# Embedding lookup, three-layer pairwise feature interaction, and a dense head

A Trainium2 kernel in raw Bass, and a series of changes to it. Each change is traced through the code, then its result is given.

The kernel takes 1024 samples in eight batch tiles of 128. For each tile the Pool queue gathers up to 32 embedding rows per sample into `emb`, while some fields of the first two tiles are picked by one-hot matmuls instead. The embeddings are saved to `x0_rows` in HBM and read back in shifted layouts into `x0rep` and `lay` and in plain rows into `squares`. In each phase (tile, layer, side) the vector engine, joined by the Pool engine in layers 1 and 2, multiplies a layer's state by `x0rep` slots into the rings `z` and `z_pool`, the tensor engine accumulates the weighted products in one of three `acc` banks, and the scalar engine helps to refill `xk` for the next layer; a small dense network then makes each tile's output. Explicit semaphores order the engines and the DMA queues.

## The inputs

The reference program's inputs, by name, type and shape:

~~~text
dense_ctx: float32 [1024, 16]
ids: int32 [1024, 32]
tbl_0: float32 [1000, 16]
tbl_1: float32 [1250, 16]
tbl_2: float32 [1000, 16]
tbl_3: float32 [125000, 16]
tbl_4: float32 [1250, 16]
tbl_5: float32 [125000, 16]
tbl_6: float32 [1000, 16]
tbl_7: float32 [1250, 16]
tbl_8: float32 [1250, 16]
tbl_9: float32 [125000, 16]
tbl_10: float32 [12500, 16]
tbl_11: float32 [12500, 16]
tbl_12: float32 [125000, 16]
tbl_13: float32 [1250, 16]
tbl_14: float32 [125000, 16]
tbl_15: float32 [125000, 16]
tbl_16: float32 [12500, 16]
tbl_17: float32 [1250, 16]
tbl_18: float32 [1000, 16]
tbl_19: float32 [12500, 16]
tbl_20: float32 [12500, 16]
tbl_21: float32 [1250, 16]
tbl_22: float32 [1000, 16]
tbl_23: float32 [1250, 16]
tbl_24: float32 [1000, 16]
tbl_25: float32 [1250, 16]
tbl_26: float32 [1000, 16]
tbl_27: float32 [1250, 16]
tbl_28: float32 [12500, 16]
tbl_29: float32 [1250, 16]
tbl_30: float32 [1000, 16]
tbl_31: float32 [1250, 16]
W_top1: float32 [208, 512]
b_top1: float32 [512]
W_top2: float32 [512, 256]
b_top2: float32 [256]
W_top3: float32 [256, 1]
L0_rec_W0: float32 [32, 32, 64]
L0_rec_W1: float32 [32, 64, 64]
L0_rec_W2: float32 [32, 64, 64]
~~~

## The kernel

This version passes the check below. Parts that the changes do not touch are left out, as marked.

~~~python
from contextlib import ExitStack
import numpy as np
import concourse.bass as bass
from concourse import mybir
F32 = mybir.dt.float32
I32 = mybir.dt.int32
BF16 = mybir.dt.bfloat16
ALU = mybir.AluOpType
ACT = mybir.ActivationFunctionType
AX_X = mybir.AxisListType.X
B, M, D = 1024, 32, 16
H = 64
P = 128
NT = B // P
SIDES, BLOCKS, ROWS = 2, 2, 32
COLS = ROWS * D
WIDE = BLOCKS * COLS
TILES = M * H // P
TILES0 = 16 * M // P
F1, F2 = 512, 256
NCTX = 16
PARTS = 3
K3 = H + NCTX
A, Bs = 0, 1
QUADS, Q = 4, 32
SLOTS = M // QUADS
TURNS = 2
V, W, X = range(3)
ROTATIONS = np.array([[1, 2, 3, 4], [6, 9, 11, 14], [12, 13, 15, 16]])
GROUPS = 16
PER_GROUP = P // GROUPS
X_ROWS = M + M // 2
PITCH = B * D + 1088
E_SHIFT = (2, 3)
LAYER0 = ((0, 0, 0), (1, 0, 1), (2, 1, 2), (3, 1, 1))
LAYER0_FIRST = ((0, 0, 0), (2, 1, 2), (1, 0, 1), (3, 1, 1))
X0_GROUPS = 3
WRAP = SLOTS
PHASES = [(0, 0, A), (0, 1, A), (0, 0, Bs), (0, 2, A), (0, 1, Bs)]
for _i in range(NT):
    PHASES += [(_i, 2, A)] if _i > 0 else []
    PHASES += [(_i + 1, 0, A)] if _i + 1 < NT else []
    PHASES += [(_i, 2, Bs)]
    if _i + 1 < NT:
        PHASES += [(_i + 1, 0, Bs), (_i + 1, 1, A), (_i + 1, 1, Bs)]
NUMBER = {ph: n for n, ph in enumerate(PHASES)}
def pool_share(i, layer, side):
    if layer == 0:
        return 0
    if i == 0:
        return 4
    if i == NT - 1 or (i == NT - 2 and layer == 2):
        return 5
    return {(1, A): 4, (1, Bs): 4, (2, A): 3, (2, Bs): 2}[layer, side]
POOL_AT = {0: (), 2: (5, 10), 3: (4, 8, 11), 4: (3, 6, 9, 11), 5: (2, 4, 6, 8, 10)}
LATE_AT = (5, 7, 9, 11)
def tile_of(turn, slot):
    return turn * SLOTS + slot % 2 * (SLOTS // 2) + slot // 2
def steps_of(i, layer, side):
    if layer == 0:
        return [("dve", tile, bank, sb) for tile, bank, sb in (LAYER0_FIRST if (i, side) == (0, A) else LAYER0)]
    share = pool_share(i, layer, side)
    dve = [("dve", tile_of(turn, s), turn, s) for turn in range(TURNS)
           for s in range(SLOTS - share if turn == 0 else SLOTS)]
    pool = [("pool", tile_of(0, s), 0, s) for s in range(SLOTS - share, SLOTS)]
    out = []
    for k, step in enumerate(dve):
        at = POOL_AT[share] if (i, layer) != (0, 1) or side else LATE_AT
        while pool and at[share - len(pool)] == k:
            out.append(pool.pop(0))
        out.append(step)
    return out
STEPS = [steps_of(*ph) for ph in PHASES]
STEP_ENDS = np.cumsum([len(s) for s in STEPS]).tolist()
DVE_STEPS = [(n, k) for n, s in enumerate(STEPS) for k, step in enumerate(s) if step[0] == "dve"]
POOL_STEPS = [(n, k) for n, s in enumerate(STEPS) for k, step in enumerate(s) if step[0] == "pool"]
DVE_COUNT = {nk: c + 1 for c, nk in enumerate(DVE_STEPS)}
POOL_COUNT = {nk: c + 1 for c, nk in enumerate(POOL_STEPS)}
def step_count(n, k):
    return STEP_ENDS[n] - len(STEPS[n]) + k + 1
def last_use(n, bank):
    return max(DVE_COUNT[n, k] for k, step in enumerate(STEPS[n]) if step[0] == "dve" and step[2] == bank)
def slot_users(i, side, slot, who, count):
    return max([count[n, k] for layer in (1, 2) for n in [NUMBER[i, layer, side]]
                for k, step in enumerate(STEPS[n]) if step[0] == who and step[3] == slot], default=0)
RING, POOL_RING, ACCS, OUTS = 6, 4, 3, 2
IN_PHASE = {(0, 1, A): 4, (0, 2, A): 6, (0, 1, Bs): 6, (0, 2, Bs): 6, (1, 1, A): 5, (1, 1, Bs): 5}
EARLY = 20
def later_gathers():
    queue = [(j, m) for j in range(2, NT) for m in range(M)]
    out = {}
    at = 0
    for i, layer, side in PHASES:
        count = {0: 0, 1: (M - EARLY) // 2, 2: EARLY // 2}[layer]
        count = IN_PHASE.get((i, layer, side), 0 if i == 0 else count)
        out[i, layer, side] = queue[at:at + count]
        at += count
    return out
LATER = later_gathers()
SUM_ROWS = [(layer, side) for layer in range(3) for side in range(SIDES)]
LAST_IN3 = Bs * BLOCKS * ROWS
SUMS = {}
for _n, _ph in enumerate(PHASES[:-1]):
    SUMS.setdefault(next(m for m in range(_n + 1, len(PHASES)) if PHASES[m][1]), []).append(_ph)
def sums_after(n, k):
    at = {1: (8,), 2: (7, 9)}[len(SUMS[n])] if n in SUMS else ()
    return [SUMS[n][at.index(k)]] if k in at else []
SUMMED = [ph for n in sorted(SUMS) for ph in SUMS[n]] + [PHASES[-1]]
H1_AT, H2_AT, Y_AT = (1, Bs, 12), (2, A, 6), (2, A, 13)
PICKED = (((0, 2), (6, 24)), ((18, 22, 26, 30),), ((4, 8), (1,)), ((7, 17, 27),), ((13, 21, 29),), ((23, 25), (31,)))
PICKS = [(0, g) for g in range(6)] + [(1, g) for g in range(4)]
LINES, PER_LINE = 125, (8, 10)
MOST = max(PER_LINE)
WHOLE = 1.5 * 2 ** 23
SPREAD_AT = (0, 1, 2, 3, 0, 1, 4, 4, 4, 4)
ACC_AT = (0, 1, 2, 0, 1, 2, 1, 2, 1, 2)
HOTS = 3
PICKED_EVEN = 3
def earlier_user(banks, q):
    return max([k + 1 for k in range(q) if banks[k] == banks[q]], default=0)
ALL_PICKED = sorted(m for group in PICKED for run in group for m in run)
GATHERED = [[m for m in range(M) if m not in [t for j, g in PICKS if j == i for run in PICKED[g] for t in run]]
            for i in range(NT)]
FIRST_GATHERS = [[m for m in GATHERED[0] if m % 2 == odd] for odd in range(2)]
FIRST_SAVES = 4
W0_LOADS = 12
LOADED_BY_ACT = (0, 2, 18, 22, 4, 8, 7, 13, 23, 25)
N_TOP_LOADS = 6
TURNED = ((0, 0, A),)
def build(nc, ids, ctx_t, tables, sel, ident, w0a, w0b, w0d, w1, w2, wt1, bt1, wt2, bt2, wt3, out):
    with ExitStack() as stack:
        def sb(name, shape, dt=F32):
            return stack.enter_context(nc.sbuf_tensor(name, shape, dt))
        def sem(name):
            return stack.enter_context(nc.semaphore(name))
# ... lines 136 to 144 left out
        idx = sb("idx", [P, NT, M], I32)
        emb = sb("emb", [P, 2, M, D])
        x0rep = sb("x0rep", [P, X0_GROUPS, SLOTS, WIDE])
        lay = sb("lay", [P, SIDES, len(E_SHIFT), WIDE])
        squares = sb("squares", [P, SIDES, WIDE])
        xk_copy = sb("xk_copy", [P, SIDES, WIDE])
        z = sb("z", [P, RING, WIDE])
        z_pool = sb("z_pool", [P, POOL_RING, WIDE])
        quotient = sb("quotient", [P, len(PER_LINE), M])
        line = sb("line", [P, 2, len(PER_LINE), M], BF16)
# ... lines 155 to 169 left out
        y_last = sb("y_last", [1, P])
        flat = x0rep[:, X0_GROUPS - 1].rearrange("p s c -> p (s c)")
        lines_end = len(ALL_PICKED) * MOST * D
        lines = flat[0:LINES, 0:lines_end].rearrange("p (t c) -> p t c", c=MOST * D)
# ... lines 174 to 176 left out
        def per_line(m):
            return tables[m].shape[0] // LINES
        def of_group(g):
            group = [m for run in PICKED[g] for m in run]
            n = per_line(group[0])
            return group, len(group), n, PER_LINE.index(n)
        w0a_sb, w0b_sb = [z[:, n, 0:TILES0 * H].rearrange("p (t k) -> p t k", t=TILES0) for n in range(2)]
        xk = stack.enter_context(nc.psum_tensor("xk", [P, TURNS, WIDE], F32))
        acc = stack.enter_context(nc.psum_tensor("acc", [P, ACCS, COLS], F32))
        top = stack.enter_context(nc.psum_tensor("top", [P, COLS], F32))
        def spread_bank(q):
            k = SPREAD_AT[q]
            return xk[:, k // 2, k % 2 * COLS:(k % 2 + 1) * COLS] if k < 4 else top
        w0ab_in = sem("w0ab_in")
        w0_summed = sem("w0_summed")
        w0_twice_in = sem("w0_twice_in")
        w1_wrap_in = sem("w1_wrap_in")
        w2_wrap_in = sem("w2_wrap_in")
        w0_in = sem("w0_in")
        w1_in = sem("w1_in")
        w2_in = sem("w2_in")
        top_in = sem("top_in")
        idx_first_in = sem("idx_first_in")
        idx_second_in = sem("idx_second_in")
        idx_in = sem("idx_in")
        gathered_first = [sem(f"gathered_first{g}") for g in range(len(FIRST_GATHERS))]
        gathered = [sem(f"gathered{e}") for e in range(2)]
        saved_first = sem("saved_first")
        x0_saved = [sem(f"x0_saved{e}") for e in range(2)]
        counted = sem("counted")
        constants = sem("constants")
        quotients = sem("quotients")
        lines_known = sem("lines_known")
        rests_known = sem("rests_known")
        lines_in = [sem(f"lines_in{g}") for g in range(len(PICKED))]
        spread = sem("spread")
        hot = sem("hot")
        masked = sem("masked")
        picked = sem("picked")
        cleared_out = sem("cleared_out")
        picked_out = sem("picked_out")
        w0d_in = sem("w0d_in")
        ctx_in = sem("ctx_in")
        lay_in = [[sem(f"lay_in{side}_{n}") for n in range(len(E_SHIFT))] for side in range(SIDES)]
        rows_turned = sem("rows_turned")
        rows_copied = sem("rows_copied")
        rows_in = [sem(f"rows_in{side}") for side in range(SIDES)]
        x0_in = [[sem(f"x0_in{g}_{s}") for s in range(SLOTS)] for g in range(X0_GROUPS)]
        squares_ready = sem("squares_ready")
        xk_copied = sem("xk_copied")
# ... lines 227 to 251 left out
        x0_rows = nc.dram_tensor("x0_rows", (X_ROWS, PITCH), F32)
        w0_twice = nc.dram_tensor("w0_twice", (P // M, 2, M * TILES0 * H), F32).ap()
        w1_wrap = nc.dram_tensor("w1_wrap", (P, WRAP, H), F32)
        w2_wrap = nc.dram_tensor("w2_wrap", (P, WRAP, H), F32)
        block = stack.enter_context(nc.Block())
        def lays_before(i, side):
            return sum((j, 0, side) not in TURNED for j in range(i + 1))
        def copied_before(n):
            return sum(PHASES[m][1] < 2 for m in range(n + 1))
        def load_w0(queue, lo, hi):
            here_by = [0 * ROTATIONS[V], 0 * ROTATIONS[W], ROTATIONS[V], 0 * ROTATIONS[X]]
            there_by = [ROTATIONS[V], ROTATIONS[W], ROTATIONS[W], ROTATIONS[X]]
            for t, q in [divmod(n, P // M) for n in range(lo, hi)]:
                shift = int(there_by[t][q] - here_by[t][q])
                r = (shift - 1) // 2
                first = 0 if shift % 2 == 0 else 1
                start = int(first - here_by[t][q]) % M
                rows = w0_twice[q].rearrange("n (r t k) -> (n r) t k", r=M, t=TILES0)[start:start + M, t, :]
                tiles = w0_sb[r::PER_GROUP, 0:TILES0:TILES0 - 1, :] if shift % 2 == 0 else w0_sb[r::PER_GROUP, 1:3, :]
                queue.dma_start(tiles, rows.rearrange("(g e) k -> g e k", e=2)).then_inc(w0_in, 16)
        def make_wrap(queue, wrap, src, done):
            for at, t in ((0, TILES - WRAP // 2), (WRAP // 2, 0)):
                queue.dma_start(bass.AP(wrap, at * H, [[WRAP * H, P], [1, WRAP // 2 * H]]),
                                src[:, t:t + WRAP // 2, :].rearrange("p t k -> p (t k)")).then_inc(done, 16)
        def load_lines(queue, by_act, g):
            for m in of_group(g)[0]:
                if (m in LOADED_BY_ACT) == by_act:
                    queue.dma_start(lines[:, ALL_PICKED.index(m), 0:per_line(m) * D],
                                    tables[m].rearrange("(p j) d -> p (j d)", p=LINES)).then_inc(lines_in[g], 16)
        @block.sync
        def _(sp):
            sp.dma_start(idx[:, 0, :], ids[0:P, :]).then_inc(idx_first_in, 16)
            load_lines(sp, False, 0)
            for dst, src in ((w0a_sb, w0a), (w0b_sb, w0b)):
                sp.dma_start(dst, src).then_inc(w0ab_in, 16)
            sp.dma_start(idx[:, 1, :], ids[P:2 * P, :]).then_inc(idx_second_in, 16)
            load_lines(sp, False, 1)
            sp.wait_ge(w0_summed, 2)
            for n in range(2):
                sp.dma_start(w0_twice[:, n, :].rearrange("q (r t k) -> q r t k", r=M, t=TILES0), w0a_sb).then_inc(w0_twice_in, 16)
            for g in range(2, len(PICKED)):
                load_lines(sp, False, g)
            make_wrap(sp, w1_wrap, w1, w1_wrap_in)
            sp.dma_start(idx[:, 2:NT, :], ids[2 * P:B, :].rearrange("(t p) m -> p t m", p=P)).then_inc(idx_in, 16)
            def save_x0(i, lo, hi, row, done):
                dst = bass.AP(x0_rows, row * PITCH + i * P * D, [[D, P], [PITCH, hi - lo], [1, D]])
                sp.dma_start(dst, emb[:, i % 2, lo:hi, :]).then_inc(done, 16)
            def columns(i, side):
                return (i * SIDES + side) * WIDE
            def load_lay(i, side, n):
                src = bass.AP(x0_rows, E_SHIFT[n] * PITCH + columns(i, side),
                              [[2 * PITCH, GROUPS], [2 * PITCH, PER_GROUP], [1, WIDE]])
                sp.dma_start(lay[:, side, n, :], src).then_inc(lay_in[side][n], 16)
            def load_rows(i, side):
                if i == 0:
                    sp.wait_ge(cleared, 1)
                sp.dma_start(squares[0:M, side, :],
                             bass.AP(x0_rows, columns(i, side), [[PITCH, M], [1, WIDE]])).then_inc(rows_in[side], 16)
            def load_x0(i, side, slot):
                g = (i * SIDES + side) % X0_GROUPS
                src = bass.AP(x0_rows, slot * PITCH + columns(i, side),
                              [[2 * PITCH, GROUPS], [0, PER_GROUP], [1, WIDE]])
                sp.dma_start(x0rep[:, g, slot, :], src).then_inc(x0_in[g][slot], 16)
            def load_side(i, side):
                if i > 0:
                    sp.wait_ge(step_done, STEP_ENDS[NUMBER[i - 1, 0, side]])
                load_rows(i, side)
                load_lay(i, side, 0)
                if i > 0:
                    load_lay(i, side, 1)
                for slot in range(SLOTS):
                    bi, bs = divmod(i * SIDES + side - X0_GROUPS, SIDES)
                    if bi >= 0:
                        sp.wait_ge(z_ready, slot_users(bi, bs, slot, "dve", DVE_COUNT))
                        used = slot_users(bi, bs, slot, "pool", POOL_COUNT)
                        if used:
                            sp.wait_ge(z_pool_ready, used)
                    load_x0(i, side, slot)
                    if slot == 1 and i == 0:
                        load_lay(i, side, 1)
            def save_first(odd):
                sp.wait_ge(gathered_first[odd], 16 * len(FIRST_GATHERS[odd]))
                sp.wait_ge(picked_out, PICKED_EVEN if odd == 0 else len(PICKED))
                for lo, hi, row in ((0, M, odd), (0, X_ROWS - M, M + odd)):
                    dst = bass.AP(x0_rows, row * PITCH, [[D, P], [2 * PITCH, (hi - lo) // 2], [1, D]])
                    sp.dma_start(dst, emb[:, 0, lo + odd:hi:2, :]).then_inc(saved_first, 16)
            save_first(0)
            sp.wait_ge(w0_twice_in, 32)
            load_w0(sp, W0_LOADS, W0_LOADS + 2)
            sp.wait_ge(saved_first, 32)
            for slot in range(0, SLOTS, 2):
                load_x0(0, A, slot)
            load_w0(sp, W0_LOADS + 2, TILES0 * P // M)
            save_first(1)
            sp.wait_ge(saved_first, 64)
            for slot in range(1, SLOTS, 2):
                load_x0(0, A, slot)
                if slot == 1:
                    load_rows(0, A)
            make_wrap(sp, w2_wrap, w2, w2_wrap_in)
            load_side(0, Bs)
            sp.dma_start(wt1_sb[:, 0, :], wt1[0:P, :]).then_inc(top_in, 16)
            sp.dma_start(wt1_sb[0:K3, 1, :], wt1[P:P + K3, :]).then_inc(top_in, 16)
            sp.dma_start(wt2_sb[:], wt2.rearrange("(t p) n -> p t n", p=P)).then_inc(top_in, 16)
            sp.dma_start(wt3_sb[:], wt3).then_inc(top_in, 16)
            sp.dma_start(bt1_sb[:], bt1).then_inc(top_in, 16)
            sp.dma_start(bt2_sb[:], bt2).then_inc(top_in, 16)
            for i in range(1, NT):
                turn = (i + 1) // 2
                sp.wait_ge(gathered[i % 2], 16 * sum(len(GATHERED[j]) for j in range(i, 0, -2)))
                if i == 1:
                    sp.wait_ge(picked_out, len(PICKS))
                save_x0(i, 0, M, 0, x0_saved[i % 2])
                save_x0(i, 0, X_ROWS - M, M, x0_saved[i % 2])
                sp.wait_ge(x0_saved[i % 2], 32 * turn)
                load_side(i, A)
                load_side(i, Bs)
                if i > 1:
                    sp.wait_ge(unit_taken, 3 * (i - 2) + 3)
# ... lines 371 to 380 left out
        def _(pool):
            def gather(i, m, landed):
                pool.indirect_dma_start(
                    out=emb[:, i % 2, m, :], out_offset=None, in_=tables[m],
                    in_offset=bass.IndirectOffsetOnAxis(ap=idx[:, i, m:m + 1], axis=0),
                ).then_inc(landed, 16)
            pool.iota(ident_f[:], [[1, P]], base=0, channel_multiplier=-1, allow_small_or_imprecise_dtypes=True
                      ).then_inc(counted, 1)
            pool.iota(count_p[:], [[0, 1]], base=0, channel_multiplier=1, allow_small_or_imprecise_dtypes=True
                      ).then_inc(counted, 1)
            pool.iota(count_j[:], [[1, MOST]], base=0, channel_multiplier=0, allow_small_or_imprecise_dtypes=True
                      ).then_inc(counted, 1)
            pool.iota(from_row[:].rearrange("p (g e) -> p g e", e=PER_GROUP), [[1, GROUPS], [1, PER_GROUP]],
                      base=E_SHIFT[0] // 2, channel_multiplier=-1, allow_small_or_imprecise_dtypes=True).then_inc(counted, 1)
            pool.wait_ge(idx_first_in, 16)
            for g, group in enumerate(FIRST_GATHERS):
                for m in group:
                    gather(0, m, gathered_first[g])
            pool.wait_ge(idx_second_in, 16)
            for m in GATHERED[1]:
                gather(1, m, gathered[1])
            def gather_later(j, m):
                if m == 0:
                    if j == 2:
                        pool.wait_ge(idx_in, 16)
                        pool.wait_ge(saved_first, 16 * FIRST_SAVES)
                    else:
                        pool.wait_ge(x0_saved[j % 2], 32 * ((j - 1) // 2))
                gather(j, m, gathered[j % 2])
            for n, (i, layer, side) in enumerate(PHASES):
                if layer == 0:
                    continue
                later = LATER[i, layer, side]
                mine = [k for k, step in enumerate(STEPS[n]) if step[0] == "pool"]
                done = 0
                for c, k in enumerate(mine):
# ... lines 417 to 419 left out
                    done = more
                    slot = STEPS[n][k][3]
                    g = i * SIDES + side
                    pool.wait_ge(x0_in[g % X0_GROUPS][slot], 16 * (g // X0_GROUPS + 1))
                    pool.wait_ge(xk_copied, copied_before(NUMBER[i, layer - 1, side]))
                    count = POOL_COUNT[n, k]
                    if count > POOL_RING:
                        pool.wait_ge(step_done, step_count(*POOL_STEPS[count - 1 - POOL_RING]))
                    pool.tensor_mul(z_pool[:, (count - 1) % POOL_RING, :], x0rep[:, g % X0_GROUPS, slot, :],
                                    xk_copy[:, side, :]).then_inc(z_pool_ready, 1)
        @block.tensor
        def _(pe):
            halves = [slice(n * H, (n + 1) * H) for n in range(2)]
            def keep_busy(count, at):
                for n in range(2 * count):
                    pe.matmul(at[halves[n % 2], :], w1_sb[:, 0, :],
                              w1_sb[:, 0:COLS // H, :].rearrange("p t k -> p (t k)"), start=True, stop=True)
            def columns_of(m, half):
                return slice(m * P + half * H, m * P + (half + 1) * H)
            def make_h1(i):
                if i == 0:
# ... lines 441 to 451 left out
            def make_h2(i):
                pe.wait_ge(unit_taken, 3 * i + 1)
                for m in range(F2 // P):
                    for k in range(F1 // P):
                        for half in range(2):
                            last = pe.matmul(top[halves[half], m * P:(m + 1) * P], wt2_sb[:, k, columns_of(m, half)],
                                             h1[:, k, :], start=(k == 0), stop=(k == F1 // P - 1))
                last.then_inc(unit_ready, 1)
            def make_y(i):
                pe.wait_ge(unit_taken, 3 * i + 2)
                for k in range(F2 // P):
                    for half in range(2):
                        last = pe.matmul(top[halves[half], 0:1], h2[:, k, halves[half]], wt3_sb[:, k:k + 1],
                                         start=(k == 0), stop=(k == F2 // P - 1))
                last.then_inc(unit_ready, 1)
# ... lines 467 to 499 left out
            def spread_lines(q):
                i, g = PICKS[q]
                group, _, _, kind = of_group(g)
                pe.wait_ge(lines_known, i + 1)
                if earlier_user(SPREAD_AT, q):
                    pe.wait_ge(hot, earlier_user(SPREAD_AT, q))
                for t, m in enumerate(group):
                    op = pe.matmul(spread_bank(q)[0:LINES, t * P:(t + 1) * P],
                                   line[:, i, kind, m:m + 1].to_broadcast([P, LINES]), ident_b[:], start=True, stop=True)
                op.then_inc(spread, 1)
            def pick(q):
                _, g = PICKS[q]
                group, _, n, _ = of_group(g)
                pe.wait_ge(lines_in[g], 16 * len(group))
                pe.wait_ge(hot, q + 1)
                if earlier_user(ACC_AT, q):
                    pe.wait_ge(cleared_out, earlier_user(ACC_AT, q))
                for t, m in enumerate(group):
                    op = pe.matmul(acc[:, ACC_AT[q], t * n * D:(t + 1) * n * D], hots[:, q % HOTS, t * P:(t + 1) * P],
                                   lines[:, ALL_PICKED.index(m), 0:n * D], start=True, stop=True)
                op.then_inc(picked, 1)
            def turn_rows(odd):
                pe.wait_ge(gathered_first[odd], 16 * len(FIRST_GATHERS[odd]))
                pe.wait_ge(picked_out, PICKED_EVEN if odd == 0 else len(PICKED))
                if odd:
                    pe.wait_ge(rows_copied, 1)
                else:
                    pe.wait_ge(hot, 4)
                for d in range(D):
                    op = pe.matmul(xk[0:M // 2, 1, d * BLOCKS * ROWS:(d + 1) * BLOCKS * ROWS], emb[:, 0, odd:M:2, d], ident_f[:, 0:BLOCKS * ROWS],
                                   start=True, stop=True)
                op.then_inc(rows_turned, 1)
            def select_rows(layout):
                pe.wait_ge(rows_copied, layout + 1)
                if layout == 0:
                    pe.wait_ge(hot, 6)
                for c in range(BLOCKS):
                    for half in range(2):
                        op = pe.matmul(xk[halves[half], layout, c * COLS:(c + 1) * COLS], select[:, halves[half]],
                                       lay[0:M // 2, A, layout, c * COLS:(c + 1) * COLS], start=True, stop=True)
                op.then_inc(xk_ready[layout], 1)
# ... lines 541 to 565 left out
            for n, (i, layer, side) in enumerate(PHASES):
# ... lines 567 to 576 left out
                for k, (who, tile, _, _) in enumerate(STEPS[n]):
                    if i > 0 and (layer, side, k) == H1_AT:
                        make_h1(i - 1)
                    if i > 0 and (layer, side, k) == H2_AT:
                        make_h2(i - 1)
                    if i > 0 and (layer, side, k) == Y_AT:
                        make_y(i - 1)
                    if who == "pool":
                        src = z_pool[:, (POOL_COUNT[n, k] - 1) % POOL_RING, :]
                        pe.wait_ge(z_pool_ready, POOL_COUNT[n, k])
                    else:
                        src = z[:, (DVE_COUNT[n, k] - 1) % RING, :]
                        pe.wait_ge(z_ready, DVE_COUNT[n, k])
                    last = k == len(STEPS[n]) - 1
                    if layer == 0 and last:
                        pe.wait_ge(squares_ready, i * SIDES + side + 1)
                        for c in range(BLOCKS):
                            pe.matmul(bank[c * H:(c + 1) * H, :], w0d_sb[:],
                                      squares[:, side, c * COLS:(c + 1) * COLS],
                                      start=False, stop=False)
                    for c in range(BLOCKS):
                        mm = pe.matmul(bank[c * H:(c + 1) * H, :], w[:, tile, :], src[:, c * COLS:(c + 1) * COLS],
                                       start=(k == 0), stop=last)
                    mm.then_inc(step_done, 1)
            make_last()
        @block.scalar
        def _(act):
            def load_w(dst, src, tiles, done, pieces):
                half = SLOTS // 2
                for turn, lo, hi, h, t in pieces:
                    for odd in range(2):
                        at = turn * SLOTS + odd * half
                        rows = bass.AP(src, ((odd * H + h) * tiles + t) * H,
                                       [[(PER_GROUP * tiles + 1) * H, hi - lo], [tiles * H, PER_GROUP], [1, half * H]])
                        act.dma_start(dst[lo * PER_GROUP:hi * PER_GROUP, at:at + half, :].rearrange("p t k -> p (t k)"),
                                      rows).then_inc(done, 16)
            STRAIGHT = ((0, 0, 8, 0, 0), (0, 8, 12, 0, 8), (1, 0, 4, Q, 0), (1, 4, 12, 0, 4))
            WRAPPED = ((0, 12, 16, Q, 0), (1, 12, 16, 0, 0))
            def copy_rows(odd):
                act.wait_ge(rows_turned, odd + 1)
                act.activation(lay[0:M // 2, A, odd, :].rearrange("p (b d) -> p b d", d=D),
                               xk[0:M // 2, 1, :].rearrange("p (d b) -> p b d", d=D), ACT.Copy).then_inc(rows_copied, 1)
            for g in range(len(PICKED)):
                load_lines(act, True, g)
            act.wait_ge(cleared, 1)
            act.dma_start(w0d_sb[0:M, :], w0d).then_inc(w0d_in, 16)
            act.wait_ge(w0_twice_in, 32)
            load_w0(act, 0, 8)
            copy_rows(0)
            load_w0(act, 8, W0_LOADS)
            load_w(w1_sb, w1.tensor, TILES, w1_in, STRAIGHT[:2])
            copy_rows(1)
            load_w(w1_sb, w1.tensor, TILES, w1_in, STRAIGHT[2:])
            def square(i, side):
                act.wait_ge(rows_in[side], 16 * (i + 1))
                of_side = squares[0:M, side, :]
                act.activation(of_side, of_side, ACT.Square).then_inc(squares_ready, 1)
            square(0, A)
            act.wait_ge(w1_wrap_in, 32)
            load_w(w1_sb, w1_wrap, WRAP, w1_in, WRAPPED)
            def fill_first(n):
                if PHASES[n] in TURNED:
                    return
                i, layer, side = PHASES[n]
                if layer == 0 and n:
                    square(i, side)
                if n:
                    act.wait_ge(z_ready, last_use(n - 1, 0))
                if layer == 0:
                    act.wait_ge(lay_in[side][0], 16 * lays_before(i, side))
                    src = lay[:, side, 0, :]
                else:
                    act.wait_ge(xk_copied, copied_before(NUMBER[i, layer - 1, side]))
                    src = xk_copy[:, side, :]
                act.activation(xk[:, 0, :], src, ACT.Copy).then_inc(xk_ready[0], 1)
            def fill_first_at_once(n):
                i, layer, side = PHASES[n]
                bank = acc[:, (n - 1) % ACCS, :]
                act.wait_ge(step_done, STEP_ENDS[n - 1])
                for half in range(2):
                    op = act.activation(xk[half * H:(half + 1) * H, 0, 0:COLS], bank[0:H, :], ACT.Relu)
                op.then_inc(xk_ready[0], 1)
            def fill_second(n):
                if PHASES[n] in TURNED:
                    return
                i, layer, side = PHASES[n]
                if n:
                    act.wait_ge(z_ready, last_use(n - 1, 1))
                if layer == 0:
                    act.wait_ge(lay_in[side][1], 16 * lays_before(i, side))
                    act.activation(xk[:, 1, :], lay[:, side, 1, :], ACT.Copy).then_inc(xk_ready[1], 1)
                else:
                    act.wait_ge(xk_copied, copied_before(NUMBER[i, layer - 1, side]))
                    for q in range(QUADS):
# ... lines 671 to 703 left out
            def take_h1(i):
                if i == 0:
                    act.wait_ge(top_in, 16 * N_TOP_LOADS)
                act.wait_ge(unit_ready, 3 * i + 1)
                for m in range(F1 // P):
                    op = act.activation(h1[:, m, :], top[:, m * P:(m + 1) * P], ACT.Relu,
                                        bias=bt1_sb[:, m:m + 1])
                op.then_inc(unit_taken, 1)
            def take_h2(i):
                act.wait_ge(unit_ready, 3 * i + 2)
                for m in range(F2 // P):
                    op = act.activation(h2[:, m, :], top[:, m * P:(m + 1) * P], ACT.Relu,
                                        bias=bt2_sb[:, m:m + 1])
                op.then_inc(unit_taken, 1)
            def take_y(i):
                act.wait_ge(unit_ready, 3 * i + 3)
                if i > 0:
                    act.wait_ge(y_out, 16 * i)
                act.activation(y_sb[:], top[:, 0:1], ACT.Copy).then_inc(unit_taken, 1)
            taken = 0
            for n, (i, layer, side) in enumerate(PHASES):
# ... lines 725 to 743 left out
                if n == 1:
                    act.wait_ge(x0_in[0][SLOTS - 1], 16)
                    load_w(w2_sb, w2.tensor, TILES, w2_in, STRAIGHT)
                    act.wait_ge(w2_wrap_in, 32)
                    load_w(w2_sb, w2_wrap, WRAP, w2_in, WRAPPED)
                    act.dma_start(in3[H:K3, :], ctx_t[:, 0:P]).then_inc(ctx_in, 16)
# ... lines 750 to 780 left out
        def _(dve):
# ... lines 782 to 784 left out
            for dst, src in ((ident_b, ident_f), (ident_f, ident_f), (select, from_row)):
                dve.tensor_single_scalar(dst[:], src[:], 0.0, ALU.is_equal).then_inc(constants, 1)
            dve.wait_ge(constants, 3)
            dve.scalar_tensor_tensor(select[:], from_row[:], float(GROUPS), select[:], ALU.is_equal, ALU.add
                                     ).then_inc(constants, 1)
            def split_ids(i):
                for kind, n in enumerate(PER_LINE):
                    op = dve.tensor_scalar(quotient[:, kind, :], idx[:, i, :], (n - 1) / 2, 1 / n, ALU.subtract, ALU.mult)
                op.then_inc(quotients, 1)
                dve.wait_ge(quotients, 2 * i + 1)
                dve.tensor_single_scalar(quotient[:], quotient[:], WHOLE, ALU.add).then_inc(quotients, 1)
                dve.wait_ge(quotients, 2 * i + 2)
                dve.tensor_single_scalar(line[:, i], quotient[:], WHOLE, ALU.subtract).then_inc(lines_known, 1)
                dve.wait_ge(lines_known, i + 1)
                for kind, n in enumerate(PER_LINE):
                    op = dve.scalar_tensor_tensor(rest[:, i, kind, :], line[:, i, kind, :], -float(n), idx[:, i, :],
                                                  ALU.mult, ALU.add)
                op.then_inc(rests_known, 1)
            def find_lines(q):
                _, count, _, _ = of_group(PICKS[q][1])
                dve.wait_ge(spread, q + 1)
                if q >= HOTS:
                    dve.wait_ge(picked, q - HOTS + 1)
                dve.tensor_scalar(hots[:, q % HOTS, 0:count * P], spread_bank(q)[0:LINES, 0:count * P],
                                  count_p[0:LINES, 0:1], None, ALU.is_equal).then_inc(hot, 1)
            def run_of(tile, m):
                return tile[:, m[0]:m[-1] + 1:m[1] - m[0] if len(m) > 1 else 1]
            def find_rows(q):
                i, g = PICKS[q]
                _, _, n, kind = of_group(g)
                dve.wait_ge(rests_known, i + 1)
                at = 0
                for run in PICKED[g]:
                    shape = [P, len(run), n]
                    op = dve.tensor_tensor(mask[:, q % 2, at * n:(at + len(run)) * n].rearrange("p (t j) -> p t j", j=n),
                                           run_of(rest[:, i, kind], run).unsqueeze(2).to_broadcast(shape),
                                           count_j[:, 0:n].unsqueeze(1).to_broadcast(shape), ALU.is_equal)
                    at += len(run)
                op.then_inc(masked, 1)
            def clear_others(q):
                _, count, n, _ = of_group(PICKS[q][1])
                dve.wait_ge(picked, q + 1)
                dve.wait_ge(masked, q + 1)
                wide = count * n * D
                dve.tensor_tensor(chosen[:, q % 2, 0:wide].rearrange("p (r d) -> p r d", d=D),
                                  acc[:, ACC_AT[q], 0:wide].rearrange("p (r d) -> p r d", d=D),
                                  mask[:, q % 2, 0:count * n].unsqueeze(2).to_broadcast([P, count * n, D]), ALU.mult
                                  ).then_inc(cleared_out, 1)
            def take_rows(q):
                i, g = PICKS[q]
                _, count, n, _ = of_group(g)
                dve.wait_ge(cleared_out, q + 1)
                rows = chosen[:, q % 2, 0:count * n * D].rearrange("p (t j d) -> p t d j", j=n, d=D)
                at = 0
                for run in PICKED[g]:
                    op = dve.tensor_reduce(run_of(emb[:, i], run), rows[:, at:at + len(run)], AX_X, ALU.add)
                    at += len(run)
                op.then_inc(picked_out, 1)
            def pick_rows(q):
                clear_others(q)
                if q + 1 < len(PICKS):
                    find_rows(q + 1)
                if q + 2 < len(PICKS):
                    find_lines(q + 2)
                take_rows(q)
# ... lines 850 to 857 left out
            last = P - M
            dve.tensor_add(w0a_sb[0:last, TILES0 - 1, :], w0a_sb[0:last, TILES0 - 1, :],
                           w0b_sb[0:last, TILES0 - 1, :]).then_inc(w0_summed, 1)
            for q in range(7):
                if q == 3:
                    dve.wait_ge(idx_second_in, 16)
                    split_ids(1)
                pick_rows(q)
            dve.wait_ge(w0_twice_in, 32)
            between = {1: 7, 2: 8, 4: 9}
            def sum_over_d(phase):
                i, layer, side = phase
                n = NUMBER[phase]
                dve.wait_ge(acc_taken, n + 1)
                dve.tensor_reduce(row_sums[:, i % 2, SUM_ROWS.index((layer, side)), :],
                                  layer_out[:, n % OUTS, :].rearrange("p (b d) -> p b d", d=D), AX_X, ALU.add
                                  ).then_inc(reduced, 1)
            for n, (i, layer, side) in enumerate(PHASES):
                g = i * SIDES + side
                filled = [False, False]
                if n == 1:
                    pick_rows(between[len(STEPS[0])])
                    dve.wait_ge(step_done, STEP_ENDS[0])
                    for half in range(2):
                        op = dve.tensor_single_scalar(xk[half * H:(half + 1) * H, 0, COLS:WIDE], acc[H:P, 0, :], 0.0, ALU.max)
                    op.then_inc(half_filled, 1)
                    dve.wait_ge(half_filled, 1)
                mine = [(k, step) for k, step in enumerate(STEPS[n]) if step[0] == "dve"]
                for c, (k, (_, _, bank, other)) in enumerate(mine):
                    count = DVE_COUNT[n, k]
                    if n == 0 and k in between:
                        pick_rows(between[k])
                    if count > RING:
                        dve.wait_ge(step_done, step_count(*DVE_STEPS[count - 1 - RING]))
                    if not filled[bank]:
                        dve.wait_ge(xk_ready[bank], n + 1)
                        filled[bank] = True
                    if layer < 2:
                        dve.wait_ge(x0_in[g % X0_GROUPS][other], 16 * (g // X0_GROUPS + 1))
                    src = x0rep[:, g % X0_GROUPS, other, :]
                    dve.tensor_mul(z[:, (count - 1) % RING, :], xk[:, bank, :], src).then_inc(z_ready, 1)
                    for phase in sums_after(n, c):
                        sum_over_d(phase)
# ... lines 901 to 916 left out
def kernel(**inputs):
# ... lines 918 to 920 left out
    f = {k: np.asarray(v) for k, v in inputs.items()}
    row = np.arange(M)
    pick = np.zeros((M, TILES + 1 + len(ROTATIONS), P), np.float32)
    for p in range(P):
# ... lines 925 to 931 left out
    there_by = ROTATIONS[[V, W, W, X]]
    assert sorted((there_by - here_by).ravel()) == list(range(1, 17)) and (there_by - here_by)[-1, -1] == 16
    here = (row + here_by[:, :, None]) % M
    there = (row + there_by[:, :, None]) % M
    w0 = f["L0_rec_W0"]
# ... lines 937 to 956 left out
    ap = {n: nc.dram_tensor(n, a.shape, mybir.dt.from_np(a.dtype), kind="ExternalInput").ap()
          for n, a in arrays.items()}
    out = nc.dram_tensor("y", (NT, P), F32, kind="ExternalOutput").ap()
# ... lines 960 to 964 left out
~~~

## The check

Each version is built for the chip and then run in the instruction-level simulator with its race detector on. The run must end, and the outputs must be finite and agree with the reference within bounds. A version can fail by a data race (a PSUM bank conflict among them), a semaphore race, a deadlock, NaN or inf, wrong values, a read of memory that it has not written, or a refusal by the build. The simulator fills memory that was never written with NaN and refuses most reads of bytes that still belong to an earlier tile.

## Change 1, to the kernel above

~~~diff
--- before.py
+++ after.py
@@ -48,7 +48,7 @@
     if layer == 0:
         return 0
     if i == 0:
-        return 4
+        return 4 if (layer, side) == (1, A) else 3
     if i == NT - 1 or (i == NT - 2 and layer == 2):
         return 5
     return {(1, A): 4, (1, Bs): 4, (2, A): 3, (2, Bs): 2}[layer, side]
@@ -122,7 +122,6 @@
 GATHERED = [[m for m in range(M) if m not in [t for j, g in PICKS if j == i for run in PICKED[g] for t in run]]
             for i in range(NT)]
 FIRST_GATHERS = [[m for m in GATHERED[0] if m % 2 == odd] for odd in range(2)]
-FIRST_SAVES = 4
 W0_LOADS = 12
 LOADED_BY_ACT = (0, 2, 18, 22, 4, 8, 7, 13, 23, 25)
 N_TOP_LOADS = 6
@@ -201,7 +200,7 @@
         idx_in = sem("idx_in")
         gathered_first = [sem(f"gathered_first{g}") for g in range(len(FIRST_GATHERS))]
         gathered = [sem(f"gathered{e}") for e in range(2)]
-        saved_first = sem("saved_first")
+        saved_first = [sem(f"saved_first{odd}") for odd in range(2)]
         x0_saved = [sem(f"x0_saved{e}") for e in range(2)]
         counted = sem("counted")
         constants = sem("constants")
@@ -273,6 +272,12 @@
             for at, t in ((0, TILES - WRAP // 2), (WRAP // 2, 0)):
                 queue.dma_start(bass.AP(wrap, at * H, [[WRAP * H, P], [1, WRAP // 2 * H]]),
                                 src[:, t:t + WRAP // 2, :].rearrange("p t k -> p (t k)")).then_inc(done, 16)
+        def save_first(queue, odd):
+            queue.wait_ge(gathered_first[odd], 16 * len(FIRST_GATHERS[odd]))
+            queue.wait_ge(picked_out, PICKED_EVEN if odd == 0 else len(PICKED))
+            for lo, hi, row in ((0, M, odd), (0, X_ROWS - M, M + odd)):
+                dst = bass.AP(x0_rows, row * PITCH, [[D, P], [2 * PITCH, (hi - lo) // 2], [1, D]])
+                queue.dma_start(dst, emb[:, 0, lo + odd:hi:2, :]).then_inc(saved_first[odd], 16)
         def load_lines(queue, by_act, g):
             for m in of_group(g)[0]:
                 if (m in LOADED_BY_ACT) == by_act:
@@ -329,26 +334,17 @@
                     load_x0(i, side, slot)
                     if slot == 1 and i == 0:
                         load_lay(i, side, 1)
-            def save_first(odd):
-                sp.wait_ge(gathered_first[odd], 16 * len(FIRST_GATHERS[odd]))
-                sp.wait_ge(picked_out, PICKED_EVEN if odd == 0 else len(PICKED))
-                for lo, hi, row in ((0, M, odd), (0, X_ROWS - M, M + odd)):
-                    dst = bass.AP(x0_rows, row * PITCH, [[D, P], [2 * PITCH, (hi - lo) // 2], [1, D]])
-                    sp.dma_start(dst, emb[:, 0, lo + odd:hi:2, :]).then_inc(saved_first, 16)
-            save_first(0)
+            save_first(sp, 0)
             sp.wait_ge(w0_twice_in, 32)
             load_w0(sp, W0_LOADS, W0_LOADS + 2)
-            sp.wait_ge(saved_first, 32)
-            for slot in range(0, SLOTS, 2):
+            sp.wait_ge(saved_first[0], 32)
+            for slot in (0, 2, 4):
                 load_x0(0, A, slot)
             load_w0(sp, W0_LOADS + 2, TILES0 * P // M)
-            save_first(1)
-            sp.wait_ge(saved_first, 64)
-            for slot in range(1, SLOTS, 2):
+            sp.wait_ge(saved_first[1], 32)
+            load_rows(0, A)
+            for slot in (1, 3, 5, 6, 7):
                 load_x0(0, A, slot)
-                if slot == 1:
-                    load_rows(0, A)
-            make_wrap(sp, w2_wrap, w2, w2_wrap_in)
             load_side(0, Bs)
             sp.dma_start(wt1_sb[:, 0, :], wt1[0:P, :]).then_inc(top_in, 16)
             sp.dma_start(wt1_sb[0:K3, 1, :], wt1[P:P + K3, :]).then_inc(top_in, 16)
@@ -403,7 +399,8 @@
                 if m == 0:
                     if j == 2:
                         pool.wait_ge(idx_in, 16)
-                        pool.wait_ge(saved_first, 16 * FIRST_SAVES)
+                        for odd in range(2):
+                            pool.wait_ge(saved_first[odd], 32)
                     else:
                         pool.wait_ge(x0_saved[j % 2], 32 * ((j - 1) // 2))
                 gather(j, m, gathered[j % 2])
@@ -625,6 +622,7 @@
             copy_rows(0)
             load_w0(act, 8, W0_LOADS)
             load_w(w1_sb, w1.tensor, TILES, w1_in, STRAIGHT[:2])
+            save_first(act, 1)
             copy_rows(1)
             load_w(w1_sb, w1.tensor, TILES, w1_in, STRAIGHT[2:])
             def square(i, side):
@@ -634,6 +632,7 @@
             square(0, A)
             act.wait_ge(w1_wrap_in, 32)
             load_w(w1_sb, w1_wrap, WRAP, w1_in, WRAPPED)
+            make_wrap(act, w2_wrap, w2, w2_wrap_in)
             def fill_first(n):
                 if PHASES[n] in TURNED:
                     return
@@ -864,7 +863,7 @@
                     split_ids(1)
                 pick_rows(q)
             dve.wait_ge(w0_twice_in, 32)
-            between = {1: 7, 2: 8, 4: 9}
+            between = {(0, 1): 7, (1, 0): 8, (1, 4): 9}
             def sum_over_d(phase):
                 i, layer, side = phase
                 n = NUMBER[phase]
@@ -876,7 +875,7 @@
                 g = i * SIDES + side
                 filled = [False, False]
                 if n == 1:
-                    pick_rows(between[len(STEPS[0])])
+                    pick_rows(between[1, 0])
                     dve.wait_ge(step_done, STEP_ENDS[0])
                     for half in range(2):
                         op = dve.tensor_single_scalar(xk[half * H:(half + 1) * H, 0, COLS:WIDE], acc[H:P, 0, :], 0.0, ALU.max)
@@ -885,8 +884,8 @@
                 mine = [(k, step) for k, step in enumerate(STEPS[n]) if step[0] == "dve"]
                 for c, (k, (_, _, bank, other)) in enumerate(mine):
                     count = DVE_COUNT[n, k]
-                    if n == 0 and k in between:
-                        pick_rows(between[k])
+                    if (n, k) in between and (n, k) != (1, 0):
+                        pick_rows(between[n, k])
                     if count > RING:
                         dve.wait_ge(step_done, step_count(*DVE_STEPS[count - 1 - RING]))
                     if not filled[bank]:
~~~

This change gives saved_first one semaphore per parity, moves the odd save and the w2_wrap copies to the scalar queue, reorders the first x0rep loads, lowers some of pool_share, and runs the last two pick_rows calls later. Two things are to be checked: whether each reader of x0_rows or overwriter of emb waits for the saves it needs, and whether pick_rows(8) and pick_rows(9) finish with acc before phase matmuls reuse it.

`save_first(sp, 0)` issues two DMAs, for rows 0, 2 to 30 and 32, 34 to 46, that bring `saved_first[0]` to 32. `save_first(act, 1)` does the same for the odd rows and `saved_first[1]`. `load_x0(0, A, slot)` reads rows slot, slot + 2 up to slot + 30, so slots 0, 2 and 4 need even rows alone and follow the first wait. `load_rows`, the other slots and `load_side(0, Bs)` follow both waits. The Pool queue waits for both at 32 before gather (2, 0), the first to overwrite `emb[:, 0]`. Each 32 counts two full saves.

`ACC_AT` puts pick 8 in bank 1 and pick 9 in bank 2, the banks of phases 1 and 2. `pick_rows(8)` precedes every vector-engine product of phase 1, whose step 0 is one of them, and its `take_rows` waits for `cleared_out`, so bank 1 has been read before `z_ready` releases phase 1's matmuls. `pick_rows(9)`, at (1, 4), likewise precedes every phase 2 product. Picks 8 and 9 themselves need at most `hot` 10 and `cleared_out` 8, which `pick_rows(7)` supplies at (0, 1).

Verdict: it passes the check.

Result: the version passed the check.

## Change 2, on top of change 1

~~~diff
--- before.py
+++ after.py
@@ -48,7 +48,7 @@
     if layer == 0:
         return 0
     if i == 0:
-        return 4 if (layer, side) == (1, A) else 3
+        return 4
     if i == NT - 1 or (i == NT - 2 and layer == 2):
         return 5
     return {(1, A): 4, (1, Bs): 4, (2, A): 3, (2, Bs): 2}[layer, side]
@@ -84,7 +84,7 @@
     return max([count[n, k] for layer in (1, 2) for n in [NUMBER[i, layer, side]]
                 for k, step in enumerate(STEPS[n]) if step[0] == who and step[3] == slot], default=0)
 RING, POOL_RING, ACCS, OUTS = 6, 4, 3, 2
-IN_PHASE = {(0, 1, A): 4, (0, 2, A): 6, (0, 1, Bs): 6, (0, 2, Bs): 6, (1, 1, A): 5, (1, 1, Bs): 5}
+IN_PHASE = {(0, 1, A): 0, (0, 2, A): 6, (0, 1, Bs): 6, (0, 2, Bs): 6, (1, 1, A): 7, (1, 1, Bs): 7}
 EARLY = 20
 def later_gathers():
     queue = [(j, m) for j in range(2, NT) for m in range(M)]
@@ -122,6 +122,7 @@
 GATHERED = [[m for m in range(M) if m not in [t for j, g in PICKS if j == i for run in PICKED[g] for t in run]]
             for i in range(NT)]
 FIRST_GATHERS = [[m for m in GATHERED[0] if m % 2 == odd] for odd in range(2)]
+FIRST_SAVES = 4
 W0_LOADS = 12
 LOADED_BY_ACT = (0, 2, 18, 22, 4, 8, 7, 13, 23, 25)
 N_TOP_LOADS = 6
@@ -272,6 +273,13 @@
             for at, t in ((0, TILES - WRAP // 2), (WRAP // 2, 0)):
                 queue.dma_start(bass.AP(wrap, at * H, [[WRAP * H, P], [1, WRAP // 2 * H]]),
                                 src[:, t:t + WRAP // 2, :].rearrange("p t k -> p (t k)")).then_inc(done, 16)
+        def columns(i, side):
+            return (i * SIDES + side) * WIDE
+        def load_x0(queue, i, side, slot):
+            g = (i * SIDES + side) % X0_GROUPS
+            src = bass.AP(x0_rows, slot * PITCH + columns(i, side),
+                          [[2 * PITCH, GROUPS], [0, PER_GROUP], [1, WIDE]])
+            queue.dma_start(x0rep[:, g, slot, :], src).then_inc(x0_in[g][slot], 16)
         def save_first(queue, odd):
             queue.wait_ge(gathered_first[odd], 16 * len(FIRST_GATHERS[odd]))
             queue.wait_ge(picked_out, PICKED_EVEN if odd == 0 else len(PICKED))
@@ -301,8 +309,6 @@
             def save_x0(i, lo, hi, row, done):
                 dst = bass.AP(x0_rows, row * PITCH + i * P * D, [[D, P], [PITCH, hi - lo], [1, D]])
                 sp.dma_start(dst, emb[:, i % 2, lo:hi, :]).then_inc(done, 16)
-            def columns(i, side):
-                return (i * SIDES + side) * WIDE
             def load_lay(i, side, n):
                 src = bass.AP(x0_rows, E_SHIFT[n] * PITCH + columns(i, side),
                               [[2 * PITCH, GROUPS], [2 * PITCH, PER_GROUP], [1, WIDE]])
@@ -312,11 +318,6 @@
                     sp.wait_ge(cleared, 1)
                 sp.dma_start(squares[0:M, side, :],
                              bass.AP(x0_rows, columns(i, side), [[PITCH, M], [1, WIDE]])).then_inc(rows_in[side], 16)
-            def load_x0(i, side, slot):
-                g = (i * SIDES + side) % X0_GROUPS
-                src = bass.AP(x0_rows, slot * PITCH + columns(i, side),
-                              [[2 * PITCH, GROUPS], [0, PER_GROUP], [1, WIDE]])
-                sp.dma_start(x0rep[:, g, slot, :], src).then_inc(x0_in[g][slot], 16)
             def load_side(i, side):
                 if i > 0:
                     sp.wait_ge(step_done, STEP_ENDS[NUMBER[i - 1, 0, side]])
@@ -331,7 +332,7 @@
                         used = slot_users(bi, bs, slot, "pool", POOL_COUNT)
                         if used:
                             sp.wait_ge(z_pool_ready, used)
-                    load_x0(i, side, slot)
+                    load_x0(sp, i, side, slot)
                     if slot == 1 and i == 0:
                         load_lay(i, side, 1)
             save_first(sp, 0)
@@ -339,12 +340,12 @@
             load_w0(sp, W0_LOADS, W0_LOADS + 2)
             sp.wait_ge(saved_first[0], 32)
             for slot in (0, 2, 4):
-                load_x0(0, A, slot)
+                load_x0(sp, 0, A, slot)
             load_w0(sp, W0_LOADS + 2, TILES0 * P // M)
             sp.wait_ge(saved_first[1], 32)
             load_rows(0, A)
-            for slot in (1, 3, 5, 6, 7):
-                load_x0(0, A, slot)
+            for slot in (5, 6, 7):
+                load_x0(sp, 0, A, slot)
             load_side(0, Bs)
             sp.dma_start(wt1_sb[:, 0, :], wt1[0:P, :]).then_inc(top_in, 16)
             sp.dma_start(wt1_sb[0:K3, 1, :], wt1[P:P + K3, :]).then_inc(top_in, 16)
@@ -624,6 +625,9 @@
             load_w(w1_sb, w1.tensor, TILES, w1_in, STRAIGHT[:2])
             save_first(act, 1)
             copy_rows(1)
+            act.wait_ge(saved_first[1], 32)
+            for slot in (1, 3):
+                load_x0(act, 0, A, slot)
             load_w(w1_sb, w1.tensor, TILES, w1_in, STRAIGHT[2:])
             def square(i, side):
                 act.wait_ge(rows_in[side], 16 * (i + 1))
~~~

This change sets pool_share back to 4 for the first batch tile, moves early gathers to later phases, shares load_x0 between queues, and issues slots 1 and 3 from the scalar queue. Two things are to be checked: whether the scalar queue's wait on saved_first[1] covers every x0_rows row those two loads read, and whether each x0_in[0] semaphore still receives exactly one load for side A.

Slot 1 reads rows 1, 3 to 31 of `x0_rows`, and slot 3 reads rows 3, 5 to 33. `save_first(act, 1)` writes rows 1 to 31 with one DMA and rows 33 to 47 with the other, odd rows only, and each adds 16 to `saved_first[1]`. Nothing else adds to that semaphore, so `act.wait_ge(saved_first[1], 32)` passes only when both have landed, row 33 included. Both saves stand ahead of the wait on the same queue, so it can be met.

The sync queue loads slots 0, 2, 4 and then 5, 6, 7; the scalar queue loads 1 and 3. That is eight slots, one load of 16 each, against waits for 16 at g = 0. The next load into group 0 is g = 3, where `load_side` first waits on `slot_users` of tile 0, side A. Those products followed the wait for 16, so the increments cannot mix.

The moved gathers still sum to 6 + 6 + 6 + 7 + 7 = 32, all of tile 2, by phase (1, 1, Bs).

Verdict: it passes the check.

Result: the version passed the check.

## Change 3, on top of change 1

~~~diff
--- before.py
+++ after.py
@@ -84,7 +84,7 @@
     return max([count[n, k] for layer in (1, 2) for n in [NUMBER[i, layer, side]]
                 for k, step in enumerate(STEPS[n]) if step[0] == who and step[3] == slot], default=0)
 RING, POOL_RING, ACCS, OUTS = 6, 4, 3, 2
-IN_PHASE = {(0, 1, A): 4, (0, 2, A): 6, (0, 1, Bs): 6, (0, 2, Bs): 6, (1, 1, A): 5, (1, 1, Bs): 5}
+IN_PHASE = {(0, 1, A): 0, (0, 2, A): 7, (0, 1, Bs): 7, (0, 2, Bs): 8, (1, 1, A): 5, (1, 1, Bs): 5}
 EARLY = 20
 def later_gathers():
     queue = [(j, m) for j in range(2, NT) for m in range(M)]
@@ -122,6 +122,7 @@
 GATHERED = [[m for m in range(M) if m not in [t for j, g in PICKS if j == i for run in PICKED[g] for t in run]]
             for i in range(NT)]
 FIRST_GATHERS = [[m for m in GATHERED[0] if m % 2 == odd] for odd in range(2)]
+FIRST_SAVES = 4
 W0_LOADS = 12
 LOADED_BY_ACT = (0, 2, 18, 22, 4, 8, 7, 13, 23, 25)
 N_TOP_LOADS = 6
@@ -200,7 +201,7 @@
         idx_in = sem("idx_in")
         gathered_first = [sem(f"gathered_first{g}") for g in range(len(FIRST_GATHERS))]
         gathered = [sem(f"gathered{e}") for e in range(2)]
-        saved_first = [sem(f"saved_first{odd}") for odd in range(2)]
+        saved_first = sem("saved_first")
         x0_saved = [sem(f"x0_saved{e}") for e in range(2)]
         counted = sem("counted")
         constants = sem("constants")
@@ -277,7 +278,7 @@
             queue.wait_ge(picked_out, PICKED_EVEN if odd == 0 else len(PICKED))
             for lo, hi, row in ((0, M, odd), (0, X_ROWS - M, M + odd)):
                 dst = bass.AP(x0_rows, row * PITCH, [[D, P], [2 * PITCH, (hi - lo) // 2], [1, D]])
-                queue.dma_start(dst, emb[:, 0, lo + odd:hi:2, :]).then_inc(saved_first[odd], 16)
+                queue.dma_start(dst, emb[:, 0, lo + odd:hi:2, :]).then_inc(saved_first, 16)
         def load_lines(queue, by_act, g):
             for m in of_group(g)[0]:
                 if (m in LOADED_BY_ACT) == by_act:
@@ -337,11 +338,11 @@
             save_first(sp, 0)
             sp.wait_ge(w0_twice_in, 32)
             load_w0(sp, W0_LOADS, W0_LOADS + 2)
-            sp.wait_ge(saved_first[0], 32)
+            sp.wait_ge(saved_first, 32)
             for slot in (0, 2, 4):
                 load_x0(0, A, slot)
             load_w0(sp, W0_LOADS + 2, TILES0 * P // M)
-            sp.wait_ge(saved_first[1], 32)
+            sp.wait_ge(saved_first, 64)
             load_rows(0, A)
             for slot in (1, 3, 5, 6, 7):
                 load_x0(0, A, slot)
@@ -399,8 +400,7 @@
                 if m == 0:
                     if j == 2:
                         pool.wait_ge(idx_in, 16)
-                        for odd in range(2):
-                            pool.wait_ge(saved_first[odd], 32)
+                        pool.wait_ge(saved_first, 16 * FIRST_SAVES)
                     else:
                         pool.wait_ge(x0_saved[j % 2], 32 * ((j - 1) // 2))
                 gather(j, m, gathered[j % 2])
~~~

This change replaces the two saved_first semaphores with a single one that both queues increment, waited on at 32 and 64, and moves early gathers out of phase (0, 1, A) into later ones. Two things are to be checked: whether saved_first reaching 32 on the sync queue means that both even saves have landed, and whether the regrouped gathers overwrite emb[:, 0] only after all its readers are done.

The sync queue issues the two even saves, each adding 16 to `saved_first`, and then reaches `sp.wait_ge(saved_first, 32)`. The scalar queue's two odd saves add 16 each to the same semaphore. They wait for `copy_rows(0)`, `gathered_first[1]` and `picked_out` at 6, and none of these depends on the sync queue having passed its wait.

The Trainium skill's page "DMA: Bandwidth & Descriptors" says that a DMA's 16 is counted up by engines that finish independently, and that two DMAs in flight on one semaphore can fill each other's count. One even save and one odd save make 32 while the other even save is still in flight. Slots 0, 2 and 4 could then be loaded from even rows that have not landed. The odd increments are unordered with the wait for 32, which is a semaphore race and a real hazard on a chip.

The regrouped gathers are not the trouble. The Pool queue waits for `16 * FIRST_SAVES` = 64, the total of all four saves, and the gathers now follow phase (0, 1, A)'s pool steps.

Verdict: it fails with a semaphore race.

Result: the version failed with a semaphore race.

~~~text
SemaphoreRace: Activation (I-3982) increments semaphore 116:saved_first from 32 to 48 and is not ordered after SP (I-80)'s wait for it >= 32, which can be met by SP (I-74) (incremented it to 16), SP (I-75) (incremented it to 32) and also by SP (I-75) (incremented it to 32) and this update: on hardware the wait may pass after either.
~~~

## Change 4, on top of change 2

~~~diff
--- before.py
+++ after.py
@@ -201,7 +201,7 @@
         idx_in = sem("idx_in")
         gathered_first = [sem(f"gathered_first{g}") for g in range(len(FIRST_GATHERS))]
         gathered = [sem(f"gathered{e}") for e in range(2)]
-        saved_first = [sem(f"saved_first{odd}") for odd in range(2)]
+        saved_first = sem("saved_first")
         x0_saved = [sem(f"x0_saved{e}") for e in range(2)]
         counted = sem("counted")
         constants = sem("constants")
@@ -285,7 +285,7 @@
             queue.wait_ge(picked_out, PICKED_EVEN if odd == 0 else len(PICKED))
             for lo, hi, row in ((0, M, odd), (0, X_ROWS - M, M + odd)):
                 dst = bass.AP(x0_rows, row * PITCH, [[D, P], [2 * PITCH, (hi - lo) // 2], [1, D]])
-                queue.dma_start(dst, emb[:, 0, lo + odd:hi:2, :]).then_inc(saved_first[odd], 16)
+                queue.dma_start(dst, emb[:, 0, lo + odd:hi:2, :]).then_inc(saved_first, 16)
         def load_lines(queue, by_act, g):
             for m in of_group(g)[0]:
                 if (m in LOADED_BY_ACT) == by_act:
@@ -338,11 +338,11 @@
             save_first(sp, 0)
             sp.wait_ge(w0_twice_in, 32)
             load_w0(sp, W0_LOADS, W0_LOADS + 2)
-            sp.wait_ge(saved_first[0], 32)
+            sp.wait_ge(saved_first, 32)
             for slot in (0, 2, 4):
                 load_x0(sp, 0, A, slot)
             load_w0(sp, W0_LOADS + 2, TILES0 * P // M)
-            sp.wait_ge(saved_first[1], 32)
+            sp.wait_ge(saved_first, 64)
             load_rows(0, A)
             for slot in (5, 6, 7):
                 load_x0(sp, 0, A, slot)
@@ -400,8 +400,7 @@
                 if m == 0:
                     if j == 2:
                         pool.wait_ge(idx_in, 16)
-                        for odd in range(2):
-                            pool.wait_ge(saved_first[odd], 32)
+                        pool.wait_ge(saved_first, 16 * FIRST_SAVES)
                     else:
                         pool.wait_ge(x0_saved[j % 2], 32 * ((j - 1) // 2))
                 gather(j, m, gathered[j % 2])
@@ -625,7 +624,7 @@
             load_w(w1_sb, w1.tensor, TILES, w1_in, STRAIGHT[:2])
             save_first(act, 1)
             copy_rows(1)
-            act.wait_ge(saved_first[1], 32)
+            act.wait_ge(saved_first, 64)
             for slot in (1, 3):
                 load_x0(act, 0, A, slot)
             load_w(w1_sb, w1.tensor, TILES, w1_in, STRAIGHT[2:])
~~~

This change merges the two saved_first semaphores into one that the sync and scalar queues both increment, with waits at 32 and 64. Two things are to be checked: whether saved_first reaching 32 on the sync queue means that the even rows of x0_rows have landed before slots 0, 2 and 4 are loaded, and whether every wait that needs all four saves asks for 64.

Ahead of `sp.wait_ge(saved_first, 32)` the sync queue has issued the two even saves, worth 16 each. `save_first(act, 1)` now adds its two 16s to the same semaphore from the scalar queue. Its conditions are `copy_rows(0)` being past, `gathered_first[1]` and `picked_out` at 6; no line makes it wait until the sync queue has passed 32.

So the wait can be met by 16 from an even save and 16 from an odd one, with rows of the other even save still missing. The Trainium skill's page "DMA: Bandwidth & Descriptors" describes this for DMAs that share a semaphore: early completions of one fill the count meant for another. Slots 0, 2 and 4 read even rows of `x0_rows` and could fetch old bytes. The odd increments race with the wait for 32, on a chip as well.

The other waits ask for enough: 64 on the sync queue before `load_rows(0, A)`, 64 on the scalar queue before slots 1 and 3, and `16 * FIRST_SAVES` = 64 on the Pool queue. Four saves give exactly 64.

Verdict: it fails with a semaphore race.

Result: the version failed with a semaphore race.

~~~text
SemaphoreRace: Activation (I-3993) increments semaphore 116:saved_first from 32 to 48 and is not ordered after SP (I-80)'s wait for it >= 32, which can be met by SP (I-74) (incremented it to 16), SP (I-75) (incremented it to 32) and also by SP (I-75) (incremented it to 32) and this update: on hardware the wait may pass after either.
~~~

## Change 5, on top of change 1

~~~diff
--- before.py
+++ after.py
@@ -84,7 +84,7 @@
     return max([count[n, k] for layer in (1, 2) for n in [NUMBER[i, layer, side]]
                 for k, step in enumerate(STEPS[n]) if step[0] == who and step[3] == slot], default=0)
 RING, POOL_RING, ACCS, OUTS = 6, 4, 3, 2
-IN_PHASE = {(0, 1, A): 4, (0, 2, A): 6, (0, 1, Bs): 6, (0, 2, Bs): 6, (1, 1, A): 5, (1, 1, Bs): 5}
+IN_PHASE = {(0, 1, A): 0, (0, 2, A): 7, (0, 1, Bs): 7, (0, 2, Bs): 8, (1, 1, A): 5, (1, 1, Bs): 5}
 EARLY = 20
 def later_gathers():
     queue = [(j, m) for j in range(2, NT) for m in range(M)]
~~~

This change edits only IN_PHASE, taking the later gathers out of phase (0, 1, A) and spreading them over the other phases of the first batch tile. Two things are to be checked: whether LATER still issues every gather of a batch tile before the saves that wait on gathered need it, and whether each gather into emb[:, 0] comes after that buffer's saves and turn_rows have read it.

`later_gathers` walks `PHASES` and cuts its queue by count. Tile 0's phases now take 0 + 7 + 7 + 8 = 22 gathers in place of 4 + 6 + 6 + 6 = 22, and phases (1, 1, A) and (1, 1, Bs) take 5 each. That makes 32, so all of tile 2 is issued by phase (1, 1, Bs), and every later slice is unchanged. The sync queue waits for `gathered[0]` at 16 * 32 only in its turn i = 2, after both `load_side` calls of tile 1, which load what the Pool steps of (1, 1, A) and (1, 1, Bs) need. No wait runs in a circle.

Gather (2, 0) waits for `saved_first[0]` and `saved_first[1]` at 32, which covers all four saves. It now stands in phase (0, 2, A), behind the four Pool steps of (0, 1, A). Each of those waits for `xk_copied` at `copied_before(0)` = 1, the copy of phase 0's result that it multiplies. That result rests on `select_rows(1)`, which waits for `rows_copied` 2, and `copy_rows(1)` waits for `rows_turned` 2. Both `turn_rows` calls have therefore finished with `emb[:, 0]`.

Verdict: it passes the check.

Result: the version passed the check.
